# A change to a kernel

A Trainium2 kernel in Tile for eight cores. Each change is traced through the code before it is run; then its result is given, and at the end why.

## The inputs

From the reference program:

~~~python
kernel_name = 'mk_conv_seq_d1_conv_nchw512_r2_c1aab3'
_drawn_inputs = setup_float32
def setup_float32(seed: int=0):
    np.random.seed(seed)
    _w = jnp.asarray
    def _rec_inputs():
        import jax
        import jax.numpy as jnp
        _gk = jax.random.key(0)
        x = 7.22e-05 + 1 * jax.random.normal(jax.random.fold_in(_gk, 1), (4, 256, 32, 32), jnp.float32)
        return x
    x = _rec_inputs()
    def _L0_conv_setup():
        import jax, jax.numpy as jnp
        import numpy as np
        C = 256
        CQK = C // 8
        key = jax.random.key(0)
        ks = jax.random.split(key, 7)
        s = 0.02
        x = jax.random.normal(ks[0], (4, C, 32, 32), dtype=jnp.float32)
        Wq = jax.random.normal(ks[1], (CQK, C), dtype=jnp.float32) * s
        bq = jnp.zeros((CQK,), dtype=jnp.float32)
        Wk = jax.random.normal(ks[2], (CQK, C), dtype=jnp.float32) * s
        bk = jnp.zeros((CQK,), dtype=jnp.float32)
        Wv = jax.random.normal(ks[3], (C, C), dtype=jnp.float32) * s
        bv = jnp.zeros((C,), dtype=jnp.float32)
        return {'x': x, 'Wq': Wq, 'bq': bq, 'Wk': Wk, 'bk': bk, 'Wv': Wv, 'bv': bv}
    _L0_conv_all = _L0_conv_setup()
    _L0_conv_in = {k: v for k, v in _L0_conv_all.items() if k in ('Wq', 'bq', 'Wk', 'bk', 'Wv', 'bv')}
    del _L0_conv_all
    return {'x': x, 'L0_conv_Wq': _L0_conv_in['Wq'], 'L0_conv_bq': _L0_conv_in['bq'], 'L0_conv_Wk': _L0_conv_in['Wk'], 'L0_conv_bk': _L0_conv_in['bk'], 'L0_conv_Wv': _L0_conv_in['Wv'], 'L0_conv_bv': _L0_conv_in['bv']}
def setup_float32(seed=0):
    import zlib
    import numpy as np
    out = dict(_drawn_inputs(seed))
    spreads = {'L0_conv_bq': (0.0, 0.8), 'L0_conv_bk': (0.0, 0.8), 'L0_conv_bv': (0.0, 0.1)}
    factors = {'L0_conv_Wq': 4.268, 'L0_conv_Wk': 4.042, 'L0_conv_Wv': 3.241}
    for name, (base, spread) in spreads.items():
        noise = np.random.default_rng([zlib.crc32(name.encode()), seed]).standard_normal(out[name].shape)
        drawn = base * np.exp(spread * noise) if base else spread * noise
        out[name] = jnp.asarray(drawn.astype(out[name].dtype))
    for name, factor in factors.items():
        out[name] = (out[name] * factor).astype(out[name].dtype)
    return out
def setup_inputs():
    return {k: jnp.asarray(v).astype(jnp.bfloat16) for k, v in setup_float32(0).items()}
~~~

## The kernel

This version passes the check below.

~~~python
import concourse.bass as bass
from concourse import mybir
from concourse.libnrt import (
    PhysicalAddress,
    get_dma_mask_from_physical,
    logical_to_physical_core_id,
)
from concourse.masks import make_identity
P = 128
BF = mybir.dt.bfloat16
F32 = mybir.dt.float32
ACT = mybir.ActivationFunctionType
ALU = mybir.AluOpType
AX = mybir.AxisListType
ENG = mybir.EngineType
NT = 4
VW = 130
def input_shard_spec():
    return {
        "x": (("core_a", "core_b"), None, None, None),
        "L0_conv_Wv": ("hbm", None),
    }
def kernel(tc, ins, outs):
    nc = tc.nc
    x = ins["x"].rearrange("b (k p) h w -> p (b k) (h w)", p=P)
    out = outs[0].rearrange("b (k p) h w -> p (b k) (h w)", p=P).rearrange(
        "p a (t j) -> p a t j", t=NT
    )
    wq, wk, wv = ins["L0_conv_Wq"], ins["L0_conv_Wk"], ins["L0_conv_Wv"]
    bq, bk, bv = ins["L0_conv_bq"], ins["L0_conv_bk"], ins["L0_conv_bv"]
    def place(arm):
        rank = arm.logical % 8
        base = arm.logical - rank
        phys = [
            logical_to_physical_core_id(base + r, arm.node_id_4, trn_type="TRN2")
            for r in range(8)
        ]
        return rank, phys
    with (
        tc.sbuf_pool(name="sb", bufs=1) as sb,
        tc.sbuf_pool(name="wk", bufs=2) as wkp,
        tc.psum_pool(name="ps", bufs=1) as psp,
    ):
        x_sb = sb.tile([P, 2, 1024], BF, name="x_sb")
        wqk_sb = sb.tile([64, 256], BF, name="wqk_sb")
        wv_sb = sb.tile([P, 256], BF, name="wv_sb")
        bq_sb = sb.tile([32, 1], BF, name="bq_sb")
        bk_sb = sb.tile([P, 1], BF, name="bk_sb")
        bv_sb = sb.tile([P, 2], BF, name="bv_sb")
        bv32 = sb.tile([P, 2], F32, name="bv32")
        xb = sb.tile([P, 2, NT, P], F32, name="xb")
        own = [sb.tile([P, 2, 2, P], BF, name=f"own{i}") for i in range(NT)]
        recv = sb.tile([P, NT, 3, 2, 2, P], BF, name="recv")
        ident = sb.tile([P, P], BF, name="ident")
        warm = sb.tile([P, 512], BF, name="warm")
        wT = [sb.tile([P, P], BF, name=f"wT{k}") for k in range(2)]
        wvT = sb.tile([P, 2, P], BF, name="wvT")
        vT = sb.tile([P, 2, 8, VW], BF, name="vT")
        qd = sb.tile([P, NT, P], BF, name="qd")
        ka = sb.tile([P, 1024], BF, name="ka")
        junk = sb.tile([P, 512], BF, name="junk")
        with tc.collective(
            replica_groups=[list(range(8))],
            shared_outs=[recv[:], vT[:], *(t[:] for t in own)],
            sems=NT * 4 + 1,
        ) as cc:
            vsem = cc.sems[NT * 4]
            with tc.manual_schedule(
                engines={ENG.PE, ENG.Activation, ENG.DVE, ENG.SP, ENG.Pool}
            ):
                nc.sync.dma_start(out=x_sb[:, :, 0:512], in_=x[:, :, 0:512])
                nc.scalar.dma_start(out=wqk_sb[0:32, :], in_=wq[:, :])
                nc.sync.dma_start(out=wqk_sb[32:64, :], in_=wk[:, :])
                nc.sync.dma_start(out=x_sb[:, :, 512:1024], in_=x[:, :, 512:1024])
                nc.sync.dma_start(out=wv_sb[:], in_=wv[:, :])
                nc.vector.memset(warm[:], 0.0)
                nc.vector.memset(qd[0:96], 0.0)
                hv = nc.vector.partition_id() % 2
                ha = nc.scalar.partition_id() % 2
                tab = wkp.tile([P, 1], F32, name="tab")
                nc.scalar.activation(tab[:], warm[:, 0:1], ACT.Exp)
                nc.gpsimd.dma_start(out=bk_sb[96:128, :], in_=bk[:].unsqueeze(1))
                make_identity(nc, ident[:])
                nc.gpsimd.dma_start(out=bq_sb[:], in_=bq[:].unsqueeze(1))
                nc.gpsimd.dma_start(out=bv_sb[:], in_=bv[:].rearrange("(k p) -> p k", p=P))
                hg = nc.gpsimd.partition_id() % 2
                nc.gpsimd.memset(ka[0:96], -1.0)
                nc.gpsimd.memset(vT[:, 0, :, P:VW], 1.0)
                nc.gpsimd.tensor_copy(bv32[:], bv_sb[:])
                x_t = x_sb[:].rearrange("p k (t h i) -> p k t h i", t=NT, h=2)
                def residual(f, ch):
                    k = hg if ch == 0 else 1 - hg
                    nc.gpsimd.tensor_scalar(
                        xb[:, ch, 2 * f : 2 * f + 2, :],
                        x_t[:, bass.ds(k, 1), 2 * f : 2 * f + 2, bass.ds(hg, 1), :],
                        bv32[:, bass.ds(k, 1)],
                        None,
                        op0=ALU.add,
                    )
                def bank(i, shape, name, dt=F32):
                    return psp.tile(shape, dt, name=name, offset=2048 * i)
                pwm = bank(5, [P, 512], "pwm")
                for cols in (512, 512, 512, 512, 512, 256):
                    nc.tensor.matmul(
                        pwm[:, 0:cols], warm[:, 0:P], warm[:, 0:cols], start=True, stop=True
                    )
                pw = bank(1, [P, 2, 64], "pw", BF)
                for kc in range(2):
                    nc.tensor.transpose(
                        pw[:, kc, :], wqk_sb[:, kc * P : (kc + 1) * P], ident[0:64, 0:64]
                    )
                for kc in range(2):
                    nc.vector.tensor_copy(
                        wT[kc][:].rearrange("p (w g d) -> p w g d", w=2, g=2),
                        pw[:, kc, :]
                        .rearrange("p (w d) -> p w d", w=2)
                        .unsqueeze(2)
                        .to_broadcast([P, 2, 2, 32]),
                    )
                pqk = [bank(0, [P, 512], "pqk0"), bank(4, [P, 512], "pqk1")]
                def qk_mm(f):
                    for kc in range(2):
                        nc.tensor.matmul(
                            pqk[f][:],
                            wT[kc][:],
                            x_sb[:, kc, f * 512 : (f + 1) * 512],
                            start=kc == 0,
                            stop=kc == 1,
                        )
                def k_evac(f):
                    nc.scalar.activation(
                        ka[96:128, f * 512 : (f + 1) * 512],
                        pqk[f][96:128, :],
                        ACT.Identity,
                        bias=bk_sb[96:128, :],
                    )
                def q_cols(it, n, h):
                    f, t = it // 2, it % 2
                    src = pqk[f][0:32, :].rearrange("p (t h i) -> p t h i", t=2, h=2)[
                        :, t : t + n, bass.ds(h, 1), :
                    ]
                    return qd[96:128, it : it + n, :], src
                def s1_half(it, h):
                    if isinstance(s1[it], list):
                        return s1[it][h][:]
                    return s1[it][:, h * 512 : (h + 1) * 512]
                def s1_mm(it, h):
                    nc.tensor.matmul(
                        s1_half(it, h),
                        qd[:, it, :],
                        ka[:, h * 512 : (h + 1) * 512],
                        start=True,
                        stop=True,
                    )
                def v_proj(c):
                    pv = bank(6 + c, [P, 4, P], f"pv{c}")
                    for j in range(4):
                        jt = c * 4 + j
                        for kc in range(2):
                            nc.tensor.matmul(
                                pv[:, j, :],
                                x_sb[:, kc, jt * P : (jt + 1) * P],
                                wvT[:, kc, :],
                                start=kc == 0,
                                stop=kc == 1,
                            )
                    return pv
                def v_evac(c, pv):
                    nc.scalar.copy(vT[:, 0, c * 4 : (c + 1) * 4, 0:P], pv[:])
                row_max = {}
                s1, s2, e, acc, rec = {}, {}, {}, {}, {}
                def max_part(it, h):
                    src = s1_half(it, h)
                    if h == 0:
                        row_max[it] = wkp.tile([P, 2], F32, name="mh")
                        nc.vector.reduce_max(row_max[it][:, 0:1], src, axis=AX.X)
                    else:
                        nc.vector.tensor_scalar(
                            junk[:],
                            src,
                            row_max[it][:, 0:1],
                            None,
                            op0=ALU.max,
                            op1=ALU.max,
                            accum_out=row_max[it][:, 1:2],
                        )
                def full_max(it):
                    row_max[it] = wkp.tile([P, 2], F32, name="mh")
                    nc.vector.reduce_max(row_max[it][:, 1:2], s1[it][:], axis=AX.X)
                def make_diag(it):
                    m = row_max[it]
                    nc.vector.tensor_scalar(
                        qd[0:96, it, 0:96], ident[0:96, 0:96], m[0:96, 1:2], None, op0=ALU.mult
                    )
                    nc.vector.tensor_scalar(
                        qd[0:32, it, 96:128],
                        ident[96:128, 96:128],
                        m[96:128, 1:2],
                        None,
                        op0=ALU.mult,
                    )
                def sT_mm(it):
                    s2[it] = [bank(h + (4 if it == 2 else 0), [P, 4, P], f"s2_{it}_{h}") for h in range(2)]
                    for jt in range(8):
                        nc.tensor.matmul(
                            s2[it][jt // 4][:, jt % 4, :],
                            ka[:, jt * P : (jt + 1) * P],
                            qd[:, it, :],
                            start=True,
                            stop=True,
                        )
                def exp(it, h):
                    if h == 0:
                        e[it] = wkp.tile([P, 8, P], BF, name="e")
                    nc.scalar.activation(e[it][:, h * 4 : (h + 1) * 4, :], s2[it][h][:], ACT.Exp)
                def av(it, ch, lo, hi):
                    if lo == 0 and ch == 0:
                        acc[it] = [
                            bank((2, 2, 4, 6)[it] + c, [P, 512], f"acc{it}_{c}") for c in range(2)
                        ]
                    n = P + 1 - ch
                    for jt in range(lo, hi):
                        nc.tensor.matmul(
                            acc[it][ch][:, 0:n],
                            e[it][:, jt, :],
                            vT[:, ch, jt, 0:n],
                            start=jt == 0,
                            stop=jt == 7,
                        )
                def recip(it):
                    rec[it] = wkp.tile([P, 1], F32, name="r")
                    nc.vector.reciprocal(rec[it][:], acc[it][0][:, P : P + 1])
                o = {}
                def scale(it, ch):
                    o[it, ch] = wkp.tile([P, P], BF, name=f"o{ch}")
                    nc.scalar.activation(
                        o[it, ch][:], acc[it][ch][:, 0:P], ACT.Copy, scale=rec[it][:]
                    )
                def pT(it, ch):
                    return acc[it][ch][:, 256:320].bitcast(BF)
                def out_t(it, ch):
                    nc.tensor.transpose(pT(it, ch), o[it, ch][:], ident[:])
                def finish(it, ch):
                    nc.vector.tensor_tensor(
                        own[it][:, ch, 0, :], pT(it, ch), xb[:, ch, it, :], op=ALU.add
                    )
                def add_bq(cols, eng):
                    dst, src = cols
                    if eng is nc.vector:
                        nc.vector.tensor_scalar(dst, src, bq_sb[:], None, op0=ALU.add)
                    else:
                        nc.scalar.activation(dst, src, ACT.Identity, bias=bq_sb[:])
                qk_mm(0)
                k_evac(0)
                pwv = bank(1, [P, 2, P], "pwv", BF)
                for kc in range(2):
                    nc.tensor.transpose(
                        pwv[:, kc, :], wv_sb[:, kc * P : (kc + 1) * P], ident[:]
                    )
                nc.vector.tensor_copy(wvT[:], pwv[:])
                qk_mm(1)
                add_bq(q_cols(0, 2, hv), nc.vector)
                k_evac(1)
                pv0 = v_proj(0)
                v_evac(0, pv0)
                add_bq(q_cols(2, 2, ha), nc.scalar)
                s1[0] = [bank(h, [P, 512], f"s1_0_{h}") for h in range(2)]
                s1_mm(0, 0)
                max_part(0, 0)
                s1_mm(0, 1)
                max_part(0, 1)
                residual(0, 0)
                residual(0, 1)
                residual(1, 0)
                pv1 = v_proj(1)
                v_evac(1, pv1)
                s1[1] = bank(2, [P, 1024], "s1_1")
                s1_mm(1, 0)
                s1_mm(1, 1)
                s1[2] = bank(4, [P, 1024], "s1_2")
                s1_mm(2, 0)
                s1_mm(2, 1)
                for arm in tc.SwitchCoreId([ENG.Pool], n=256):
                    rank, phys = place(arm)
                    peer = rank ^ 1
                    pa = PhysicalAddress.from_phys(phys[peer])
                    mask = get_dma_mask_from_physical(phys[rank], phys[peer])
                    cc.remote_dma(
                        vT[:, 1].rearrange("p j c -> p (j c)"),
                        vT[:, 0].rearrange("p j c -> p (j c)"),
                        remote_sem=vsem,
                        pid=pa.pnc,
                        routing_id=pa.rid,
                        dma_engine_mask=mask,
                    )
                    cc.wait_inc(vsem, bin(mask).count("1"), acquire=[vT[:, 1]])
                residual(1, 1)
                make_diag(0)
                sT_mm(0)
                exp(0, 0)
                exp(0, 1)
                full_max(1)
                make_diag(1)
                s1[3] = bank(6, [P, 1024], "s1_3")
                s1_mm(3, 0)
                s1_mm(3, 1)
                av(0, 0, 0, 4)
                av(0, 1, 0, 4)
                av(0, 0, 4, 8)
                av(0, 1, 4, 8)
                max_part(2, 0)
                recip(0)
                scale(0, 0)
                scale(0, 1)
                sT_mm(1)
                exp(1, 0)
                exp(1, 1)
                max_part(2, 1)
                make_diag(2)
                out_t(0, 0)
                out_t(0, 1)
                finish(0, 0)
                finish(0, 1)
                sT_mm(2)
                exp(2, 0)
                exp(2, 1)
                av(1, 0, 0, 8)
                av(1, 1, 0, 8)
                max_part(3, 0)
                recip(1)
                scale(1, 0)
                scale(1, 1)
                max_part(3, 1)
                make_diag(3)
                av(2, 0, 0, 4)
                out_t(1, 0)
                av(2, 0, 4, 8)
                out_t(1, 1)
                recip(2)
                finish(1, 0)
                finish(1, 1)
                scale(2, 0)
                sT_mm(3)
                exp(3, 0)
                exp(3, 1)
                av(2, 1, 0, 8)
                out_t(2, 0)
                scale(2, 1)
                finish(2, 0)
                av(3, 0, 0, 8)
                out_t(2, 1)
                finish(2, 1)
                recip(3)
                av(3, 1, 0, 8)
                scale(3, 0)
                scale(3, 1)
                out_t(3, 0)
                out_t(3, 1)
                finish(3, 0)
                finish(3, 1)
            for arm in tc.SwitchCoreId([ENG.Pool, ENG.SP], n=256):
                rank, phys = place(arm)
                masks = [get_dma_mask_from_physical(phys[r], phys[0]) for r in range(1, 8)]
                if rank == 0:
                    for it in range(NT):
                        for b in (0, 2, 1, 3):
                            src = own[it][:] if b == 0 else recv[:, it, b - 1]
                            n_in = 2 * sum(
                                bin(masks[r - 1]).count("1") for r in (2 * b, 2 * b + 1) if r
                            )
                            cc.wait_inc(cc.sems[it * 4 + b], n_in, acquire=[src])
                            nc.sync.dma_start(
                                out=out[:, 2 * b : 2 * b + 2, it],
                                in_=src.rearrange("p k h i -> p k (h i)"),
                            )
                else:
                    pa = PhysicalAddress.from_phys(phys[0])
                    for it in range(NT):
                        b, h = rank // 2, rank % 2
                        for ch in range(2):
                            k = ch ^ h
                            cc.remote_dma(
                                own[it][:, k, 1, :] if b == 0 else recv[:, it, b - 1, k, h, :],
                                own[it][:, ch, 0, :],
                                remote_sem=cc.sems[it * 4 + b],
                                pid=pa.pnc,
                                routing_id=pa.rid,
                                dma_engine_mask=masks[rank - 1],
                            )
~~~

## The check

Each version is built for the chip and then run in the instruction-level simulator with its race detector on. The run must end, and the outputs must be finite and agree with the reference within bounds. A version can fail by a data race, a semaphore race, a deadlock, NaN or inf, wrong values, a read of memory that it has not written, or a refusal by the build. The simulator fills memory that was never written with NaN and refuses most reads of bytes that still belong to an earlier tile. Tile gives a tile its slot at its first write; tiles of one tag take their slots in the order in which the code first writes them, while other ready work may be reordered; a deadlock over slots is found when the kernel is built.

## Change 1, to the kernel above

~~~diff
--- before.py
+++ after.py
@@ -17,7 +17,7 @@
 VW = 130
 def input_shard_spec():
     return {
-        "x": (("core_a", "core_b"), None, None, None),
+        "x": (("core_b", "core_a"), None, None, None),
         "L0_conv_Wv": ("hbm", None),
     }
 def kernel(tc, ins, outs):
@@ -36,6 +36,9 @@
             for r in range(8)
         ]
         return rank, phys
+    def batch(rank):
+        core_a, core_b = rank // 4, rank // 2 % 2
+        return core_b * 2 + core_a
     with (
         tc.sbuf_pool(name="sb", bufs=1) as sb,
         tc.sbuf_pool(name="wk", bufs=2) as wkp,
@@ -44,47 +47,48 @@
         x_sb = sb.tile([P, 2, 1024], BF, name="x_sb")
         wqk_sb = sb.tile([64, 256], BF, name="wqk_sb")
         wv_sb = sb.tile([P, 256], BF, name="wv_sb")
-        bq_sb = sb.tile([32, 1], BF, name="bq_sb")
+        bq_sb = sb.tile([P, 1], BF, name="bq_sb")
         bk_sb = sb.tile([P, 1], BF, name="bk_sb")
         bv_sb = sb.tile([P, 2], BF, name="bv_sb")
         bv32 = sb.tile([P, 2], F32, name="bv32")
         xb = sb.tile([P, 2, NT, P], F32, name="xb")
-        own = [sb.tile([P, 2, 2, P], BF, name=f"own{i}") for i in range(NT)]
-        recv = sb.tile([P, NT, 3, 2, 2, P], BF, name="recv")
+        full = [sb.tile([P, 4, 2, 2, P], BF, name=f"full{i}") for i in range(NT)]
         ident = sb.tile([P, P], BF, name="ident")
         warm = sb.tile([P, 512], BF, name="warm")
-        wT = [sb.tile([P, P], BF, name=f"wT{k}") for k in range(2)]
+        negid = sb.tile([P, P], BF, name="negid")
+        wkT = sb.tile([P, 2, P], BF, name="wkT")
+        wqT = sb.tile([P, 2, P], BF, name="wqT")
         wvT = sb.tile([P, 2, P], BF, name="wvT")
         vT = sb.tile([P, 2, 8, VW], BF, name="vT")
-        qd = sb.tile([P, NT, P], BF, name="qd")
-        ka = sb.tile([P, 1024], BF, name="ka")
+        kk = sb.tile([P, 1024], BF, name="kk")
+        qq = sb.tile([P, NT, P], BF, name="qq")
         junk = sb.tile([P, 512], BF, name="junk")
         with tc.collective(
             replica_groups=[list(range(8))],
-            shared_outs=[recv[:], vT[:], *(t[:] for t in own)],
-            sems=NT * 4 + 1,
+            shared_outs=[vT[:], *(t[:] for t in full)],
+            sems=NT * 2 + 1,
         ) as cc:
-            vsem = cc.sems[NT * 4]
+            vsem = cc.sems[NT * 2]
             with tc.manual_schedule(
                 engines={ENG.PE, ENG.Activation, ENG.DVE, ENG.SP, ENG.Pool}
             ):
+                def four(b):
+                    return b[:].unsqueeze(0).to_broadcast([4, 32])
                 nc.sync.dma_start(out=x_sb[:, :, 0:512], in_=x[:, :, 0:512])
                 nc.scalar.dma_start(out=wqk_sb[0:32, :], in_=wq[:, :])
-                nc.sync.dma_start(out=wqk_sb[32:64, :], in_=wk[:, :])
                 nc.sync.dma_start(out=x_sb[:, :, 512:1024], in_=x[:, :, 512:1024])
+                nc.scalar.dma_start(out=wqk_sb[32:64, :], in_=wk[:, :])
                 nc.sync.dma_start(out=wv_sb[:], in_=wv[:, :])
+                nc.sync.dma_start(out=bk_sb[:], in_=four(bk))
+                nc.sync.dma_start(out=bq_sb[:], in_=four(bq))
                 nc.vector.memset(warm[:], 0.0)
-                nc.vector.memset(qd[0:96], 0.0)
-                hv = nc.vector.partition_id() % 2
-                ha = nc.scalar.partition_id() % 2
+                hp = nc.tensor.partition_id() % 2
                 tab = wkp.tile([P, 1], F32, name="tab")
                 nc.scalar.activation(tab[:], warm[:, 0:1], ACT.Exp)
-                nc.gpsimd.dma_start(out=bk_sb[96:128, :], in_=bk[:].unsqueeze(1))
                 make_identity(nc, ident[:])
-                nc.gpsimd.dma_start(out=bq_sb[:], in_=bq[:].unsqueeze(1))
+                nc.gpsimd.tensor_scalar(negid[:], ident[:], -1.0, None, op0=ALU.mult)
                 nc.gpsimd.dma_start(out=bv_sb[:], in_=bv[:].rearrange("(k p) -> p k", p=P))
                 hg = nc.gpsimd.partition_id() % 2
-                nc.gpsimd.memset(ka[0:96], -1.0)
                 nc.gpsimd.memset(vT[:, 0, :, P:VW], 1.0)
                 nc.gpsimd.tensor_copy(bv32[:], bv_sb[:])
                 x_t = x_sb[:].rearrange("p k (t h i) -> p k t h i", t=NT, h=2)
@@ -99,56 +103,65 @@
                     )
                 def bank(i, shape, name, dt=F32):
                     return psp.tile(shape, dt, name=name, offset=2048 * i)
-                pwm = bank(5, [P, 512], "pwm")
-                for cols in (512, 512, 512, 512, 512, 256):
+                pwm = bank(4, [P, 512], "pwm")
+                for cols in (512, 512, 512, 512, 512):
                     nc.tensor.matmul(
                         pwm[:, 0:cols], warm[:, 0:P], warm[:, 0:cols], start=True, stop=True
                     )
-                pw = bank(1, [P, 2, 64], "pw", BF)
+                pw = bank(5, [P, 2, 64], "pw", BF)
                 for kc in range(2):
                     nc.tensor.transpose(
                         pw[:, kc, :], wqk_sb[:, kc * P : (kc + 1) * P], ident[0:64, 0:64]
                     )
-                for kc in range(2):
+                for w, dst in ((1, wkT), (0, wqT)):
                     nc.vector.tensor_copy(
-                        wT[kc][:].rearrange("p (w g d) -> p w g d", w=2, g=2),
-                        pw[:, kc, :]
-                        .rearrange("p (w d) -> p w d", w=2)
+                        dst[:].rearrange("p k (g d) -> p k g d", g=4),
+                        pw[:, :, w * 32 : (w + 1) * 32]
                         .unsqueeze(2)
-                        .to_broadcast([P, 2, 2, 32]),
-                    )
-                pqk = [bank(0, [P, 512], "pqk0"), bank(4, [P, 512], "pqk1")]
-                def qk_mm(f):
+                        .to_broadcast([P, 2, 4, 32]),
+                    )
+                pk = {}
+                pq = {}
+                def k_mm(i, b, lo, n):
+                    pk[i] = bank(b, [P, n], f"pk{i}")
                     for kc in range(2):
                         nc.tensor.matmul(
-                            pqk[f][:],
-                            wT[kc][:],
-                            x_sb[:, kc, f * 512 : (f + 1) * 512],
+                            pk[i][:],
+                            wkT[:, kc, :],
+                            x_sb[:, kc, lo : lo + n],
                             start=kc == 0,
                             stop=kc == 1,
                         )
-                def k_evac(f):
-                    nc.scalar.activation(
-                        ka[96:128, f * 512 : (f + 1) * 512],
-                        pqk[f][96:128, :],
-                        ACT.Identity,
-                        bias=bk_sb[96:128, :],
-                    )
-                def q_cols(it, n, h):
-                    f, t = it // 2, it % 2
-                    src = pqk[f][0:32, :].rearrange("p (t h i) -> p t h i", t=2, h=2)[
-                        :, t : t + n, bass.ds(h, 1), :
-                    ]
-                    return qd[96:128, it : it + n, :], src
+                def q_mm(it, b, n):
+                    pq[it] = bank(b, [P, n, P], f"pq{it}")
+                    for kc in range(2):
+                        nc.tensor.matmul(
+                            pq[it][:],
+                            wqT[:, kc, :],
+                            x_t[:, kc, it : it + n, bass.ds(hp, 1), :],
+                            start=kc == 0,
+                            stop=kc == 1,
+                        )
+                def add_bias(eng, dst, src, b):
+                    if eng is nc.vector:
+                        nc.vector.tensor_scalar(dst, src, b[:], None, op0=ALU.add)
+                    else:
+                        nc.scalar.activation(dst, src, ACT.Identity, bias=b[:])
+                def k_evac(eng, i, lo, n):
+                    add_bias(eng, kk[:, lo : lo + n], pk[i][:], bk_sb)
+                def q_evac(eng, it, n):
+                    add_bias(eng, qq[:, it : it + n, :], pq[it][:], bq_sb)
                 def s1_half(it, h):
                     if isinstance(s1[it], list):
                         return s1[it][h][:]
                     return s1[it][:, h * 512 : (h + 1) * 512]
-                def s1_mm(it, h):
+                def rows(g):
+                    return slice(32 * g, 32 * g + 32)
+                def s1_mm(it, h, g):
                     nc.tensor.matmul(
                         s1_half(it, h),
-                        qd[:, it, :],
-                        ka[:, h * 512 : (h + 1) * 512],
+                        qq[rows(g), it, :],
+                        kk[rows(g), h * 512 : (h + 1) * 512],
                         start=True,
                         stop=True,
                     )
@@ -167,47 +180,48 @@
                     return pv
                 def v_evac(c, pv):
                     nc.scalar.copy(vT[:, 0, c * 4 : (c + 1) * 4, 0:P], pv[:])
-                row_max = {}
+                row_max, nm = {}, {}
                 s1, s2, e, acc, rec = {}, {}, {}, {}, {}
                 def max_part(it, h):
                     src = s1_half(it, h)
                     if h == 0:
-                        row_max[it] = wkp.tile([P, 2], F32, name="mh")
-                        nc.vector.reduce_max(row_max[it][:, 0:1], src, axis=AX.X)
+                        row_max[it] = wkp.tile([P, 1], F32, name="mh")
+                        nm[it] = wkp.tile([P, 1], BF, name="m")
+                        nc.vector.reduce_max(row_max[it][:], src, axis=AX.X)
                     else:
                         nc.vector.tensor_scalar(
                             junk[:],
                             src,
-                            row_max[it][:, 0:1],
+                            row_max[it][:],
                             None,
                             op0=ALU.max,
                             op1=ALU.max,
-                            accum_out=row_max[it][:, 1:2],
+                            accum_out=nm[it][:],
                         )
                 def full_max(it):
-                    row_max[it] = wkp.tile([P, 2], F32, name="mh")
-                    nc.vector.reduce_max(row_max[it][:, 1:2], s1[it][:], axis=AX.X)
-                def make_diag(it):
-                    m = row_max[it]
-                    nc.vector.tensor_scalar(
-                        qd[0:96, it, 0:96], ident[0:96, 0:96], m[0:96, 1:2], None, op0=ALU.mult
-                    )
-                    nc.vector.tensor_scalar(
-                        qd[0:32, it, 96:128],
-                        ident[96:128, 96:128],
-                        m[96:128, 1:2],
-                        None,
-                        op0=ALU.mult,
-                    )
-                def sT_mm(it):
-                    s2[it] = [bank(h + (4 if it == 2 else 0), [P, 4, P], f"s2_{it}_{h}") for h in range(2)]
-                    for jt in range(8):
+                    nm[it] = wkp.tile([P, 1], BF, name="m")
+                    nc.vector.reduce_max(nm[it][:], s1[it][:], axis=AX.X)
+                def sT_mm(it, b):
+                    s2[it] = [bank(b + h, [P, 4, P], f"s2_{it}_{h}") for h in range(2)]
+                    for j in range(4):
+                        for h in range(2):
+                            jt = h * 4 + j
+                            nc.tensor.matmul(
+                                s2[it][h][:, j, :],
+                                kk[rows(2 * h), jt * P : (jt + 1) * P],
+                                qq[rows(2 * h), it, :],
+                                start=j == 0,
+                                stop=False,
+                            )
+                def sub_max(it):
+                    for i, h in ((0, 0), (1, 1), (1, 0), (0, 1)):
+                        r = slice(64 * i, 64 * i + 64)
                         nc.tensor.matmul(
-                            s2[it][jt // 4][:, jt % 4, :],
-                            ka[:, jt * P : (jt + 1) * P],
-                            qd[:, it, :],
-                            start=True,
-                            stop=True,
+                            s2[it][h][:, :, r],
+                            nm[it][r, 0:1].to_broadcast([64, P]),
+                            negid[r, r].unsqueeze(1).to_broadcast([64, 4, 64]),
+                            start=False,
+                            stop=i != h,
                         )
                 def exp(it, h):
                     if h == 0:
@@ -216,7 +230,7 @@
                 def av(it, ch, lo, hi):
                     if lo == 0 and ch == 0:
                         acc[it] = [
-                            bank((2, 2, 4, 6)[it] + c, [P, 512], f"acc{it}_{c}") for c in range(2)
+                            bank((0, 6, 0, 2)[it] + c, [P, 512], f"acc{it}_{c}") for c in range(2)
                         ]
                     n = P + 1 - ch
                     for jt in range(lo, hi):
@@ -242,44 +256,47 @@
                     nc.tensor.transpose(pT(it, ch), o[it, ch][:], ident[:])
                 def finish(it, ch):
                     nc.vector.tensor_tensor(
-                        own[it][:, ch, 0, :], pT(it, ch), xb[:, ch, it, :], op=ALU.add
-                    )
-                def add_bq(cols, eng):
-                    dst, src = cols
-                    if eng is nc.vector:
-                        nc.vector.tensor_scalar(dst, src, bq_sb[:], None, op0=ALU.add)
-                    else:
-                        nc.scalar.activation(dst, src, ACT.Identity, bias=bq_sb[:])
-                qk_mm(0)
-                k_evac(0)
-                pwv = bank(1, [P, 2, P], "pwv", BF)
+                        full[it][:, 0, ch, 0, :], pT(it, ch), xb[:, ch, it, :], op=ALU.add
+                    )
+                def scale_v(it, ch):
+                    o[it, ch] = wkp.tile([P, P], BF, name=f"o{ch}")
+                    nc.vector.tensor_scalar(
+                        o[it, ch][:], acc[it][ch][:, 0:P], rec[it][:], None, op0=ALU.mult
+                    )
+                k_mm(0, 0, 0, 512)
+                k_evac(nc.scalar, 0, 0, 512)
+                q_mm(0, 1, 1)
+                q_evac(nc.vector, 0, 1)
+                k_mm(1, 2, 512, 256)
+                k_evac(nc.scalar, 1, 512, 256)
+                k_mm(2, 3, 768, 256)
+                pwv = bank(5, [P, 2, P], "pwv", BF)
                 for kc in range(2):
                     nc.tensor.transpose(
                         pwv[:, kc, :], wv_sb[:, kc * P : (kc + 1) * P], ident[:]
                     )
                 nc.vector.tensor_copy(wvT[:], pwv[:])
-                qk_mm(1)
-                add_bq(q_cols(0, 2, hv), nc.vector)
-                k_evac(1)
+                k_evac(nc.vector, 2, 768, 256)
+                s1[0] = [bank(4 + h, [P, 512], f"s1_0_{h}") for h in range(2)]
+                s1_mm(0, 0, 0)
+                max_part(0, 0)
+                q_mm(1, 0, 1)
+                q_mm(2, 1, 2)
+                s1_mm(0, 1, 2)
+                max_part(0, 1)
                 pv0 = v_proj(0)
                 v_evac(0, pv0)
-                add_bq(q_cols(2, 2, ha), nc.scalar)
-                s1[0] = [bank(h, [P, 512], f"s1_0_{h}") for h in range(2)]
-                s1_mm(0, 0)
-                max_part(0, 0)
-                s1_mm(0, 1)
-                max_part(0, 1)
+                q_evac(nc.scalar, 1, 1)
+                q_evac(nc.scalar, 2, 2)
                 residual(0, 0)
                 residual(0, 1)
                 residual(1, 0)
                 pv1 = v_proj(1)
                 v_evac(1, pv1)
-                s1[1] = bank(2, [P, 1024], "s1_1")
-                s1_mm(1, 0)
-                s1_mm(1, 1)
-                s1[2] = bank(4, [P, 1024], "s1_2")
-                s1_mm(2, 0)
-                s1_mm(2, 1)
+                s1[1] = bank(0, [P, 1024], "s1_1")
+                s1[2] = bank(2, [P, 1024], "s1_2")
+                for g, (it, h) in enumerate(((1, 0), (1, 1), (2, 0), (2, 1))):
+                    s1_mm(it, h, g)
                 for arm in tc.SwitchCoreId([ENG.Pool], n=256):
                     rank, phys = place(arm)
                     peer = rank ^ 1
@@ -295,94 +312,91 @@
                     )
                     cc.wait_inc(vsem, bin(mask).count("1"), acquire=[vT[:, 1]])
                 residual(1, 1)
-                make_diag(0)
-                sT_mm(0)
+                sT_mm(0, 6)
+                sub_max(0)
                 exp(0, 0)
                 exp(0, 1)
                 full_max(1)
-                make_diag(1)
-                s1[3] = bank(6, [P, 1024], "s1_3")
-                s1_mm(3, 0)
-                s1_mm(3, 1)
-                av(0, 0, 0, 4)
-                av(0, 1, 0, 4)
-                av(0, 0, 4, 8)
-                av(0, 1, 4, 8)
-                max_part(2, 0)
+                s1[3] = bank(4, [P, 1024], "s1_3")
+                s1_mm(3, 0, 0)
+                s1_mm(3, 1, 2)
+                av(0, 0, 0, 8)
+                sT_mm(1, 6)
+                sub_max(1)
+                full_max(2)
                 recip(0)
-                scale(0, 0)
-                scale(0, 1)
-                sT_mm(1)
                 exp(1, 0)
                 exp(1, 1)
-                max_part(2, 1)
-                make_diag(2)
+                av(0, 1, 0, 8)
+                scale_v(0, 0)
+                scale(0, 1)
+                max_part(3, 0)
                 out_t(0, 0)
                 out_t(0, 1)
                 finish(0, 0)
                 finish(0, 1)
-                sT_mm(2)
+                sT_mm(2, 2)
+                sub_max(2)
                 exp(2, 0)
                 exp(2, 1)
                 av(1, 0, 0, 8)
+                recip(1)
+                max_part(3, 1)
                 av(1, 1, 0, 8)
-                max_part(3, 0)
-                recip(1)
                 scale(1, 0)
                 scale(1, 1)
-                max_part(3, 1)
-                make_diag(3)
-                av(2, 0, 0, 4)
                 out_t(1, 0)
-                av(2, 0, 4, 8)
                 out_t(1, 1)
-                recip(2)
                 finish(1, 0)
                 finish(1, 1)
-                scale(2, 0)
-                sT_mm(3)
+                sT_mm(3, 4)
+                sub_max(3)
                 exp(3, 0)
                 exp(3, 1)
+                av(2, 0, 0, 8)
+                recip(2)
+                scale_v(2, 0)
                 av(2, 1, 0, 8)
+                scale(2, 1)
                 out_t(2, 0)
-                scale(2, 1)
+                out_t(2, 1)
                 finish(2, 0)
+                finish(2, 1)
                 av(3, 0, 0, 8)
-                out_t(2, 1)
-                finish(2, 1)
                 recip(3)
+                scale_v(3, 0)
                 av(3, 1, 0, 8)
-                scale(3, 0)
                 scale(3, 1)
                 out_t(3, 0)
+                finish(3, 0)
                 out_t(3, 1)
-                finish(3, 0)
                 finish(3, 1)
             for arm in tc.SwitchCoreId([ENG.Pool, ENG.SP], n=256):
                 rank, phys = place(arm)
                 masks = [get_dma_mask_from_physical(phys[r], phys[0]) for r in range(1, 8)]
                 if rank == 0:
                     for it in range(NT):
-                        for b in (0, 2, 1, 3):
-                            src = own[it][:] if b == 0 else recv[:, it, b - 1]
-                            n_in = 2 * sum(
-                                bin(masks[r - 1]).count("1") for r in (2 * b, 2 * b + 1) if r
+                        for g in range(2):
+                            src = full[it][:, 2 * g : 2 * g + 2]
+                            n_in = sum(
+                                2 * bin(masks[r - 1]).count("1")
+                                for r in range(1, 8)
+                                if batch(r) // 2 == g
                             )
-                            cc.wait_inc(cc.sems[it * 4 + b], n_in, acquire=[src])
+                            cc.wait_inc(cc.sems[it * 2 + g], n_in, acquire=[src])
                             nc.sync.dma_start(
-                                out=out[:, 2 * b : 2 * b + 2, it],
-                                in_=src.rearrange("p k h i -> p k (h i)"),
+                                out=out[:, 4 * g : 4 * g + 4, it],
+                                in_=src.rearrange("p b k h i -> p (b k) (h i)"),
                             )
                 else:
                     pa = PhysicalAddress.from_phys(phys[0])
+                    b, h = batch(rank), rank % 2
                     for it in range(NT):
-                        b, h = rank // 2, rank % 2
                         for ch in range(2):
-                            k = ch ^ h
                             cc.remote_dma(
-                                own[it][:, k, 1, :] if b == 0 else recv[:, it, b - 1, k, h, :],
-                                own[it][:, ch, 0, :],
-                                remote_sem=cc.sems[it * 4 + b],
+                                full[it][:, b, ch ^ h, h, :],
+                                full[it][:, 0, ch, 0, :],
+                                remote_sem=cc.sems[it * 2 + b // 2],
                                 pid=pa.pnc,
                                 routing_id=pa.rid,
                                 dma_engine_mask=masks[rank - 1],
~~~

### Trace

1. The hunks in order.
- Spec: `"x"` becomes `("core_b", "core_a")`, and `batch(rank)` is new.
- Tiles: `own` and `recv` become `full[it]` `[P,4,2,2,P]`. `wT`, `qd`, `ka` become `wkT`, `wqT`, `kk`, `qq`. `negid` is new and `bq_sb` grows to `[P,1]`. Semaphores go from 17 to 9, with `vsem = sems[8]`.
- Loads: `wk` moves to the scalar queue; `bk`, `bq` load as `four(b)`; `hp` is read on PE.
- Warm-up moves to bank 4, and `pw` and `pwv` to bank 5.
- Projections: `k_mm`, `q_mm`, `k_evac`, `q_evac` use banks 0 to 3.
- Scores: `s1_mm` takes 32 rows per `g`. `make_diag` goes; `sub_max` comes. `nm` is a bf16 tag "m" and `mh` shrinks.
- Accumulators start at banks (0, 6, 0, 2); `scale_v` runs on DVE.
- Schedule reordered; output is gathered in two groups per `it`.

2. Do shard and destination agree? With core_a = rank // 4 and core_b = rank // 2 % 2, `batch` gives 0,0,2,2,1,1,3,3 for ranks 0 to 7. The spec names core_b as the major axis, so a core holds batch core_b*2+core_a. Ranks 0/1, 2/3, 4/5, 6/7 still share a batch, so `peer = rank ^ 1` stays right. Closed, given that the mesh runs core_a, core_b, hbm as the old `rank // 2` implied.

3. Semaphore counts. Sender: `remote_sem=cc.sems[it * 2 + b // 2]`, two sends per `it`. Group 0 gets ranks 1, 4, 5; group 1 gets 2, 3, 6, 7. The wait sums `2 * bin(masks[r - 1]).count("1")` where `batch(r) // 2 == g`, the same sets. The largest index is 3*2+1 = 7, and `vsem` is 8. No semaphore is shared between tiles. Closed.

4. Do the remote writes overlap rank 0's own? Rank 0 writes `full[it][:, 0, ch, 0, :]`. Rank 1 has b=0, h=1 and lands in `[:, 0, ch^1, 1, :]`. Rank 7 lands in `[:, 3, ch^1, 1, :]`. All are disjoint, and nobody writes into the senders' `full`. The output read `p (b k) (h i)` for g=1 gives rows 4 to 7 of `out`, batches 2 and 3. SBUF: 4 × 4096 bytes replaces 4 × 1024 + 12288, an equal amount.

5. Biases. `four(b)` is `[4, 32]` with step 0 into `[P, 1]`; both have 128 elements, in order 32g+d. Only the shapes differ. The Trainium skill (DMA page) says a source may repeat and describes runs where the two sides' dims were split differently. Whether the builder insists on equal shapes is not shown; this stays a small risk. `wkT` holds column g*32+d = weight d, so replica g of k sits in rows 32g to 32g+31, matching the bias.

6. `q_mm`. The moving operand `x_t[:, kc, it:it+n, ds(hp,1), :]` is `[P,n,1,128]`; the output is `[P,n,P]`, at most 256 fp32 columns. `hp` is read on PE before use. `q_mm(0)` reads this core's half (`hp`) of tokens 0 to 255, `q_mm(1)` of 256 to 511, and `q_mm(2)` of each of the two blocks in 512 to 1023; together all four `it`. `kk` is covered by 0:512, 512:768 and 768:1024. Every byte of `qq` and `kk` has a writer before its first read.

7. `s1_mm`. For `s1[1]`, `s1[2]` the row tiles g = 0,1,2,3 go to banks 0,1,2,3; for it 0 and 3, g = 0 and 2 go to banks 4 and 5. No bank has two row tiles. K = 32 starts at 0, 32, 64, 96, which the tensor engine page lists as legal.

8. `sT_mm`. For it=0, h=0 uses rows 0:32 into bank 6 and h=1 rows 64:96 into bank 7. `start=j == 0` clears the bank's written-bits once; j=1..3 find clear bits and overwrite disjoint columns. All 512 columns are then written and set.

9. `sub_max`. The stationary operand is `nm` broadcast to `[64,128]`, and the moving one `negid[r, r]` repeated four times. The result in column (j, i) is the sum over p of nm[p] times −δ(p,i), which is −nm[i]. It adds where bits are set, and i=0 and i=1 cover columns 0:64 and 64:128. Both operands are bf16. The value is the row maximum per query, and the same shift reaches the denominator through the ones column, so bf16 rounding cancels.

10. Do row tiles collide here? The order is (0,0), (1,1), (1,0), (0,1). Bank h=0 gets rows 0:64, then rows 64:128 at the third. The third shares its rows with the second, so it streams after it. The tensor engine page says matmuls start and end in program order, so the first ends no later than the second. The fourth, into bank h=1, starts no earlier than the third, which follows the second on the same rows. The last `sT_mm` writes of each bank share rows with the first `sub_max` write of that bank. Ordering across row tiles is thus indirect: the language gives queue order only, warning of exactly this pair. The columns are disjoint, so no sum is touched twice. The interleave supports it, but the residual risk is a reported bank conflict.

11. `nm` as bf16 output of `reduce_max` and of `accum_out`. The operation is max, not a sum, so no precision accumulates away. SBUF bf16 output is legal; the Trainium skill does not forbid it for an accumulator. A builder refusal is possible but unsupported.

12. PSUM tiles per bank.
- 0/1: pk0 or pq0, pq1/pq2, s1_1, acc0, acc2. `full_max(1)` precedes `av(0, 0)`, and `finish(0, 1)` precedes `av(2, 0)`.
- 2/3: pk1/pk2, s1_2, s2_2, acc3. `full_max(2)` precedes `sT_mm(2, 2)`, and `exp(2, 1)` precedes `av(3, 0)`.
- 4/5: pwm/pw/pwv, s1_0, s1_3, s2_3. `max_part(3, 1)` precedes `sT_mm(3, 4)`.
- 6/7: pv, s2_0, s2_1, acc1. `exp(1, 1)` precedes `av(1, 0)`.

Every old tile's last access comes earlier in the code, so no stale read.

13. Slots with bufs=2. `m`: the third, in `full_max(2)`, needs `sub_max(0)`; the fourth, in `max_part(3, 1)`, needs `sub_max(1)`; both are earlier. `e[2]` follows `av(0, 1)`, and `e[3]` follows `av(1, 1)`. `rec[2]` follows both scalings of it 0. `o0` for it=2 follows `out_t(0, 0)`, and for it=3 follows `out_t(1, 0)`.

14. Cross-engine cycles. PE reaches `sub_max(1)` needing `full_max(1)`, which waits only on `s1_mm(1, *)`. `recip(0)` waits for `av(0, 0)`, and `av(0, 1)` waits for the peer's V, which Pool sends after both `v_evac`. `sT_mm(3)` waits for `max_part(3, 1)`, ahead of `finish(1, 0)` on DVE. No cycle.

15. Weighing. No certain fault appears. The riskiest access is the third `sub_max` matmul, a different row tile into bank h=0; `for i, h in ((0, 0), (1, 1), (1, 0), (0, 1))` closes it by putting a same-row matmul between. Smaller risks are the `[4,32]` to `[P,1]` load and the bf16 `accum_out`. The forecast is a pass.

Verdict before the run: it passes the check (chance of passing: 72 in 100).

### Result

The version failed with a data race.

~~~text
concourse.bass_interp.WorkerRaceCondition: Worker process crashed during simulation: 1 (exit code 1), 2 (exit code 1), 3 (exit code 1), 4 (exit code 1), 5 (exit code 1), 6 (exit code 1), 7 (exit code 1), 8 (exit code 1)
Worker 1 raised bass_rust.PsumBankConflict: PSUM bank conflict (core 0): PE WRITE(s2_0_0_742) and the earlier PE WRITE(s2_0_0_742) both use PSUM bank 6, partitions 0-31, and nothing orders them: the earlier instruction is PE instruction #104 and engine PE is only synchronized with PE instructions through #78. PSUM collision: two Tensor Engine matmuls from different row tiles (stationary operands at SBUF partitions 0 and 64, tiling mode 64x128) write the same PSUM bank quadrant (partitions 0-127 and 0-127) without ordering. The PE array runs different row tiles of one tiling mode concurrently;  [cut]
Prior Instruction I-752 :  PE Matmult wait:S[Pool_88]>=3 out=[dt.float32@s2_0_0_742_set:[[512, 128], [128, 4], [1, 64]]] in=[dt.bfloat16@negid_117_set:[[128, 64], [0, 4], [1, 64]], dt.bfloat16@m_187_set:[[1, 64], [0, 128]]] start_tensor_calc=False stop_tensor_calc=False tile_size=(64, 128) tile_position=(0, 0) ldweights=False  layer=timed_kernel
Current Instruction I-754 :  PE Matmult out=[dt.float32@s2_0_0_742_set+64:[[512, 128], [128, 4], [1, 64]]] in=[dt.bfloat16@negid_117_set+8256:[[128, 64], [0, 4], [1, 64]], dt.bfloat16@m_187_set+64:[[1, 64], [0, 128]]] start_tensor_calc=False stop_tensor_calc=True tile_size=(64, 128) tile_position=(64, 0) ldweights=False  update:S[PE_88]+=12 layer=timed_kernel
Prior Instruction Traceback:
File "kernel.py", line 316, in kernel
sub_max(0)
File "kernel.py", line 219, in sub_max
nc.tensor.matmul(
~~~

## Trying a fix

Step 10 found this pair: I-752 is `sub_max(0)` with i=0 at `tile_position=(0, 0)`, and I-754 is i=1 at (64, 0), both in `s2_0_0_742`, bank 6. Its interleaving gives no accepted ordering; one 128-row contraction per bank removes the second row tile.

~~~diff
--- before.py
+++ after.py
@@ -215,12 +215,11 @@
                             )
                 def sub_max(it):
-                    for i, h in ((0, 0), (1, 1), (1, 0), (0, 1)):
-                        r = slice(64 * i, 64 * i + 64)
+                    for h in range(2):
                         nc.tensor.matmul(
-                            s2[it][h][:, :, r],
-                            nm[it][r, 0:1].to_broadcast([64, P]),
-                            negid[r, r].unsqueeze(1).to_broadcast([64, 4, 64]),
+                            s2[it][h][:],
+                            nm[it][:, 0:1].to_broadcast([P, P]),
+                            negid[:].unsqueeze(1).to_broadcast([P, 4, P]),
                             start=False,
-                            stop=i != h,
+                            stop=True,
                         )
                 def exp(it, h):
~~~

Each bank gets one subtraction over all 128 rows, with 4 × 128 = 512 fp32 columns, exactly one bank. The off-diagonal zeros of `negid` leave −nm[i], added where `sT_mm` has set the bits. No space is added. The new risk is bank 7, where a 32-row tile at 64 precedes a full tile at 0; the message concerns row tiles of one mode, and these two are of different modes. Later faults may have been hidden, yet a pass is likely. Chance of passing: 82 in 100.

The patched version passed the check.

The run confirms one 128-row contraction per bank, and that the check accepts it behind the 32-row tiles of `sT_mm`; it was not run on a chip. The patch cures the fault at its source: no second 64-row tile writes the bank. It gives up the overlap of the two half-array tiles and keeps `negid` and the bf16 maximum. The same edit mends bank 7 and all four calls of `sub_max`.

## Why change 1 failed

The Trainium skill's PSUM page quotes the tiling guide: different row tiles may not access one PSUM bank at the same time, and software must synchronize them. Queue order on PE does not count between different row tiles of one tiling mode, and disjoint columns do not help where the partitions are shared. Before the change, the score matmuls contracted over all 128 rows of `ka` and `qd`, so no two row tiles met in a bank.

Chip: unclear. The page measures collisions between row tiles, but the tensor engine page gives in-order completion; this interleaved pair was not run on a chip.

The trace in hindsight. Step 10 went wrong. It named the exact pair, then relied on "The third shares its rows with the second, so it streams after it" and an argument from matmuls starting and ending in program order. That takes queue order for synchronization, though the same step noted that the language gives queue order only.

The fourth matmul against the second, both in bank 7, has the same fault; the first report ended the run before it.

Step 10 still kept a reported bank conflict as its residual risk; step 15 dropped it and called the pair closed, which is false. The smaller risks of step 15, the `[4, 32]` load and the bf16 `accum_out`, remain in the patched version, so they are settled for this check. Of the deciding steps, 8 and 9 hold: the bits are set over all 512 columns, and the product with `negid` is the negated row maximum.

To carry over. When a change makes row tiles write one PSUM bank, whether they add or overwrite, check every pair of different row tiles of one tiling mode whose outputs share a 32-partition quadrant of that bank. Neither queue order, disjoint columns nor a matmul to another bank between them counts as ordering for the check.
